# Pacing of the last batch's indirect row scatters on the GpSimd queue in the middle stage

A Trainium2 kernel in raw Bass, reviewed for correctness before it was run.

## The reference

~~~python
import numpy as np
import jax
import jax.numpy as jnp
def _softmax(x, axis=-1):
    return jax.nn.softmax(x, axis=axis)
def _gelu(x):
    return jax.nn.gelu(x, approximate=True)
def _silu(x):
    return jax.nn.silu(x)
def _sigmoid(x):
    return jax.nn.sigmoid(x)
def _layernorm(x, axis=-1, eps=1e-05):
    m = jnp.mean(x, axis=axis, keepdims=True)
    v = jnp.var(x, axis=axis, keepdims=True)
    return (x - m) / jnp.sqrt(v + eps)
def _scatter_add(tgt, idx, src, axis=0):
    return tgt.at[idx].add(src)
def _segment_sum(src, seg, n):
    return jax.ops.segment_sum(src, seg, n)
kernel_name = 'mk_conv_attn_hybrid_d2_conv_nchw512_r4_80571e'
def setup_inputs(seed: int=0):
    np.random.seed(seed)
    _w = jnp.asarray
    def _rec_inputs():
        import jax
        import jax.numpy as jnp
        _gk = jax.random.key(seed)
        x = -0.0002928 + 1 * jax.random.normal(jax.random.fold_in(_gk, 1), (8, 128, 32, 32), jnp.float32)
        return x
    x = _rec_inputs()
    def _L0_conv_setup():
        import jax, jax.numpy as jnp
        import numpy as np
        NUM_HEADS = 8
        HEAD_DIM = 16
        SCALE = HEAD_DIM ** (-0.5)
        key = jax.random.key(seed)
        k_x, k_wp, k_bp, k_wo, k_bo = jax.random.split(key, 5)
        C = 128
        inner = NUM_HEADS * HEAD_DIM
        return {'x': jax.random.normal(k_x, (8, C, 32, 32), dtype=jnp.float32), 'w_proj': jax.random.normal(k_wp, (C, 3 * inner), dtype=jnp.float32) * C ** (-0.5), 'b_proj': jax.random.normal(k_bp, (3 * inner,), dtype=jnp.float32) * 0.02, 'w_out': jax.random.normal(k_wo, (inner, C), dtype=jnp.float32) * inner ** (-0.5), 'b_out': jax.random.normal(k_bo, (C,), dtype=jnp.float32) * 0.02}
    _L0_conv_all = _L0_conv_setup()
    _L0_conv_in = {k: v for k, v in _L0_conv_all.items() if k in ('w_proj', 'b_proj', 'w_out', 'b_out')}
    del _L0_conv_all
    def _L1_attn_setup():
        import jax, jax.numpy as jnp
        import numpy as np
        Q_THRESH = 0.25
        K_THRESH = 0.25
        V_THRESH = 0.3
        MASK_THRESH = 0.1
        NEG_INF = -1000000000.0
        def _spike(u, threshold):
            return (u >= threshold).astype(u.dtype)
        key = jax.random.key(seed)
        k1, k2, k3, k4 = jax.random.split(key, 4)
        B, L, D = (4, 1024, 128)
        x_seq = jax.random.normal(k1, (B, L, D), dtype=jnp.float32)
        Wq = jax.random.normal(k2, (D, D), dtype=jnp.float32) / np.sqrt(D)
        Wk = jax.random.normal(k3, (D, D), dtype=jnp.float32) / np.sqrt(D)
        Wv = jax.random.normal(k4, (D, D), dtype=jnp.float32) / np.sqrt(D)
        return {'x_seq': x_seq, 'Wq': Wq, 'Wk': Wk, 'Wv': Wv}
    _L1_attn_all = _L1_attn_setup()
    _L1_attn_in = {k: v for k, v in _L1_attn_all.items() if k in ('Wq', 'Wk', 'Wv')}
    del _L1_attn_all
    def _L1_ffn_setup():
        import jax, jax.numpy as jnp
        import numpy as np
        E, D, H = (8, 128, 512)
        B, N = (8, 128)
        key = jax.random.key(seed)
        ks = jax.random.split(key, 4)
        def init(k, shape, fan_in):
            return jax.random.normal(k, shape, jnp.float32) * (1.0 / np.sqrt(fan_in))
        return {'x': jax.random.normal(ks[0], (B, N, D), jnp.float32), 'Wr': init(ks[1], (D, E), D), 'br': jnp.zeros((E,), jnp.float32), 'W1': init(ks[2], (E, D, H), D), 'b1': jnp.zeros((E, H), jnp.float32), 'W2': init(ks[3], (E, H, D), H), 'b2': jnp.zeros((E, D), jnp.float32)}
    _L1_ffn_all = _L1_ffn_setup()
    _L1_ffn_in = {k: v for k, v in _L1_ffn_all.items() if k in ('Wr', 'br', 'W1', 'b1', 'W2', 'b2')}
    del _L1_ffn_all
    return {'x': x, 'L0_conv_w_proj': _L0_conv_in['w_proj'], 'L0_conv_b_proj': _L0_conv_in['b_proj'], 'L0_conv_w_out': _L0_conv_in['w_out'], 'L0_conv_b_out': _L0_conv_in['b_out'], 'L1_attn_Wq': _L1_attn_in['Wq'], 'L1_attn_Wk': _L1_attn_in['Wk'], 'L1_attn_Wv': _L1_attn_in['Wv'], 'L1_ffn_Wr': _L1_ffn_in['Wr'], 'L1_ffn_br': _L1_ffn_in['br'], 'L1_ffn_W1': _L1_ffn_in['W1'], 'L1_ffn_b1': _L1_ffn_in['b1'], 'L1_ffn_W2': _L1_ffn_in['W2'], 'L1_ffn_b2': _L1_ffn_in['b2']}
def reference(x, L0_conv_w_proj, L0_conv_b_proj, L0_conv_w_out, L0_conv_b_out, L1_attn_Wq, L1_attn_Wk, L1_attn_Wv, L1_ffn_Wr, L1_ffn_br, L1_ffn_W1, L1_ffn_b1, L1_ffn_W2, L1_ffn_b2):
    import jax
    import jax.numpy as jnp
    def _L0_conv_ref(x, w_proj, b_proj, w_out, b_out):
        import jax, jax.numpy as jnp
        import numpy as np
        NUM_HEADS = 8
        HEAD_DIM = 16
        SCALE = HEAD_DIM ** (-0.5)
        B, C, H, W = x.shape
        N = H * W
        tokens = x.reshape(B, C, N).transpose(0, 2, 1)
        qkv = (tokens @ w_proj + b_proj).reshape(B, N, NUM_HEADS, 3 * HEAD_DIM)
        q, k, v = jnp.split(qkv, 3, axis=-1)
        attn = jnp.einsum('bihd,bjhd->bijh', q, k) * SCALE
        attn = jax.nn.softmax(attn, axis=2)
        res = jnp.einsum('bijh,bjhd->bihd', attn, v).reshape(B, N, NUM_HEADS * HEAD_DIM)
        out = res @ w_out + b_out + tokens
        return out.transpose(0, 2, 1).reshape(B, C, H, W)
    def _L1_attn_ref(x_seq, Wq, Wk, Wv):
        import jax, jax.numpy as jnp
        import numpy as np
        Q_THRESH = 0.25
        K_THRESH = 0.25
        V_THRESH = 0.3
        MASK_THRESH = 0.1
        NEG_INF = -1000000000.0
        def _spike(u, threshold):
            return (u >= threshold).astype(u.dtype)
        B, L, D = x_seq.shape
        u_q = jnp.einsum('bld,ed->ble', x_seq, Wq)
        u_k = jnp.einsum('bld,ed->ble', x_seq, Wk)
        u_v = jnp.einsum('bld,ed->ble', x_seq, Wv)
        s_q = _spike(u_q, Q_THRESH)
        s_k = _spike(u_k, K_THRESH)
        s_v = _spike(u_v, V_THRESH)
        score = jnp.einsum('bld,bmd->blm', s_q, s_k)
        causal = jnp.triu(jnp.ones((L, L), dtype=bool), k=1)
        score = jnp.where(causal, NEG_INF, score)
        router_mask = (score > MASK_THRESH).astype(x_seq.dtype)
        out_spike = jnp.einsum('blm,bmd->bld', router_mask, s_v)
        return out_spike
    def _L1_ffn_ref(x, Wr, br, W1, b1, W2, b2):
        import jax, jax.numpy as jnp
        import numpy as np
        E, D, H = (8, 128, 512)
        B, N = (8, 128)
        b, n, d = x.shape
        xt = x.reshape(-1, d)
        route_prob = jax.nn.softmax(xt.astype(jnp.float32) @ Wr + br, axis=-1)
        routes = jnp.argmax(route_prob, axis=-1)
        p_max = jnp.max(route_prob, axis=-1)
        def expert_step(acc, inp):
            w1, bb1, w2, bb2, e = inp
            h = jax.nn.gelu(xt @ w1 + bb1, approximate=False)
            y = h @ w2 + bb2
            return (acc + y * (routes == e)[:, None].astype(y.dtype), None)
        out, _ = jax.lax.scan(expert_step, jnp.zeros_like(xt), (W1, b1, W2, b2, jnp.arange(E)))
        out = out * (p_max / jax.lax.stop_gradient(p_max))[:, None]
        return out.reshape(b, n, d)
    def _gn(v, G=32, eps=1e-05):
        B_, C_, H_, W_ = v.shape
        g = v.reshape(B_, G, C_ // G, H_, W_)
        m = jnp.mean(g, axis=(2, 3, 4), keepdims=True)
        s = jnp.var(g, axis=(2, 3, 4), keepdims=True)
        return ((g - m) / jnp.sqrt(s + eps)).reshape(v.shape)
    def _ln_c(v, eps=1e-06):
        m = jnp.mean(v, axis=1, keepdims=True)
        s = jnp.var(v, axis=1, keepdims=True)
        return (v - m) / jnp.sqrt(s + eps)
    def _ln_t(v, eps=1e-05):
        m = jnp.mean(v, axis=-1, keepdims=True)
        s = jnp.var(v, axis=-1, keepdims=True)
        return (v - m) / jnp.sqrt(s + eps)
    def _to_tokens(v):
        B_, C_, H_, W_ = v.shape
        return v.reshape(B_, C_, H_ * W_).transpose(0, 2, 1)
    def _from_tokens(t, like):
        B_, C_, H_, W_ = like.shape
        return t.transpose(0, 2, 1).reshape(B_, C_, H_, W_)
    x = _L0_conv_ref(x, L0_conv_w_proj, L0_conv_b_proj, L0_conv_w_out, L0_conv_b_out)
    t = _to_tokens(x)
    t = t + _L1_attn_ref(_ln_t(t), L1_attn_Wq, L1_attn_Wk, L1_attn_Wv)
    t = t + _L1_ffn_ref(_ln_t(t), L1_ffn_Wr, L1_ffn_br, L1_ffn_W1, L1_ffn_b1, L1_ffn_W2, L1_ffn_b2)
    x = _from_tokens(t, x)
    return x
_drawn_inputs = setup_inputs
def setup_inputs(seed=0):
    import zlib
    import numpy as np
    out = dict(_drawn_inputs(seed))
    spreads = {'L1_ffn_br': (0.0, 0.8), 'L1_ffn_b1': (0.0, 2.0), 'L1_ffn_b2': (0.0, 2.0)}
    factors = {'L1_ffn_Wr': 8.0, 'L1_ffn_W1': 8.0, 'L1_ffn_W2': 8.0}
    for name, (base, spread) in spreads.items():
        noise = np.random.default_rng([zlib.crc32(name.encode()), seed]).standard_normal(out[name].shape)
        drawn = base * np.exp(spread * noise) if base else spread * noise
        out[name] = jnp.asarray(drawn.astype(out[name].dtype))
    for name, factor in factors.items():
        out[name] = (out[name] * factor).astype(out[name].dtype)
    return out
~~~

## The kernel before

This version passed the check below.

Parts that the change does not touch are left out, as marked.

~~~python
import concourse.bass as bass
from concourse import mybir
from contextlib import ExitStack
F32 = mybir.dt.float32
BF16 = mybir.dt.bfloat16
I32 = mybir.dt.int32
U32 = mybir.dt.uint32
ALU = mybir.AluOpType
ACT = mybir.ActivationFunctionType
AX = mybir.AxisListType
B, C, N = 8, 128, 1024
HEADS, DH = 8, 16
G = 2
HG = HEADS // G
GROWS = HG * DH
P = 128
KT = N // P
HALF = N // 2
TILES = B * KT
QK_SCALE = DH ** -0.5
Q_THRESH, K_THRESH, V_THRESH, MASK_THRESH = 0.25, 0.25, 0.3, 0.1
LN_EPS = 1e-5
E, HID = 8, 512
HC = HID // P
PARTS = 3
RUN_A = (0, 0, 3)
RUNS_B = [(0, 1, 2), (0, 2, 1)]
A, BB = 0, 64
RUN_ROWS = DH * 3
MROWS = 2
STEPS = UNITS = B * G
QB = HG * KT // 2
STACK_BUFS, TWIN_BUFS = 3, 2
STACK_DMAS, TWIN_DMAS = 9, 6
LEAD_DMAS = 4
BLOCKS = 2 * KT
S_BANKS, M_BANKS = 4, 3
S_KINDS = ("score", "proj", "v", "bias", "back", "mturn", "out")
M_KINDS = ("max", "oturn")
PROBS = 4
COPY_AT = (KT, 0)
AHEAD_FIRST, AHEAD_MAX = 22, 26
OUTS = 4
ROUNDS = ((0, 4), (1, 5), (2, 0), (3, 1), (4, 2), (5, 3))
# ... lines 45 to 117 left out
ORDER = job_order()
USES = [use for job in ORDER for use in begun_by(job)]
S_USE = {use: n for n, use in enumerate(u for u in USES if u[0] in S_KINDS)}
M_USE = {use: n for n, use in enumerate(u for u in USES if u[0] in M_KINDS)}
# ... lines 122 to 130 left out
FILL = fill_counts()
# ... lines 132 to 144 left out
def attention_kernel(nc, sb, psum, sem, x, w_proj, b_proj, w_out, b_out, t_all, mv, ident, identb, parts_dram,
# ... lines 146 to 210 left out
    N_CONST = 4
    PARTS_DMAS = 2 * G
    PUT_DMAS = (2, 3, 2)
# ... lines 214 to 227 left out
    RUNS_AT_A = [(A, *RUN_A)]
    RUNS_AT_B = [(BB, *RUNS_B[0]), (BB + 2 * DH, *RUNS_B[1])]
    RUNS_TWIN = [(0, *RUNS_B[0]), (2 * DH, *RUNS_B[1])]
# ... lines 231 to 691 left out
RING = 7
MASKS = [(m, lo, min(lo + HALF, N)) for m in range(KT) for lo in range((m + 1) * P, N, HALF)]
SCORES = [("mask", i) for i in range(4)] + [("diag", 0)] + [("mask", i) for i in range(4, 7)] + [("diag", 1)]
SCORES += [("mask", i) for i in range(7, len(MASKS))]
ROW = C + 1
REGION = (TILES + 1) * P
SLOTS = TILES + E - 1
FILLERS = E + SLOTS - TILES
# ... lines 700 to 718 left out
    if r >= 1:
        jobs += [("turn2", r - 1, j) for j in range(2)]
    if 0 <= r < B:
        jobs.append(("count", r, 1))
    if r >= 1:
        jobs.append(("logit", r - 1, None))
    if r == B:
        jobs.append(("sum", r - 1, None))
    return jobs
STAGE = [("turn", 0, j) for j in range(2)]
STAGE += [job for r in range(-1, B + 1) for job in round_jobs(r)]
IN_RING = [job for job in STAGE if job[0] not in ("logit", "sum")]
PLACE = {job: n for n, job in enumerate(IN_RING)}
def taker(job):
    return "dve" if job[0] in ("spike", "spike_v", "diag", "count") else "act"
def taken_counts():
    done, counts = {"act": 0, "dve": 0}, {}
    for job in IN_RING:
        done[taker(job)] += 1
        counts[job] = done[taker(job)]
    return counts
TAKEN = taken_counts()
def paces(r):
    jobs = [job for job in round_jobs(r) if job in PLACE]
    return [jobs[k * len(jobs) // KT] for k in range(KT)]
POOL_Z, DVE_Z2 = 4, 4
def scalar_z(b):
    return (KT - POOL_Z) * (b == 2) + (KT * (b - 1) - POOL_Z) * (b > 2)
def middle_stage(nc, sb, psum, sem, w_raw, s_raw, wr, br, t_all, z_all, mv, var1, rstd1, power, z,
                 ident, rows_in, tails, p_max, gain, slot_expert,
                  slot_start, slot_row, tail_row, s_sent, s_tail, s_table, load_weights):
    w_t = sb("w_t", [P, 3, C], F32)
    w_r = sb("w_r", [P, E], F32)
    b_r = sb("b_r", [1, KT, E], F32)
    one_row = sb("one_row", [1, P], F32)
    shift1 = sb("shift1", [P, TILES], F32)
    stats = sb("stats", [P, KT, 6], F32)
    mv2 = sb("mv2", [P, TILES, 2], F32)
    var2 = sb("var2", [P, TILES], F32)
    rstd2 = sb("rstd2", [P, TILES], F32)
    shift2 = sb("shift2", [P, TILES], F32)
    zt = [sb(f"zt{i}", [P, N], F32) for i in range(2)]
    zt2 = [sb(f"zt2_{i}", [P, N], F32) for i in range(2)]
    spikes = [[sb(f"spikes{i}{s}", [P, N], BF16) for s in range(2)] for i in range(2)]
    spikes_v = [sb(f"spikes_v{i}", [P, KT, C], BF16) for i in range(2)]
    diag = [sb(f"diag{i}", [P, KT, P], BF16) for i in range(2)]
    mask = [sb(f"mask{i}", [P, KT, N], BF16) for i in range(2)]
    causal = sb("causal", [P, P], BF16)
    before = sb("before", [P, P], BF16)
    ones = sb("ones", [P, P], BF16)
    rank = sb("rank", [P, E], F32)
    chosen = [sb(f"chosen{i}", [P, KT + 1, E], BF16) for i in range(2)]
    logit = sb("logit", [P, KT, E], F32)
    prob = sb("prob", [P, KT, E], F32)
    work = sb("work", [P, KT, E], F32)
    place = sb("place", [P, KT, E], F32)
    above = sb("above", [P, KT, E], F32)
    own = sb("own", [P, KT, E], F32)
    col = [sb(f"col{i}", [P, KT], F32) for i in range(5)]
    run = [sb(f"run{i}", [P, E], F32) for i in range(2)]
    pos = sb("pos", [P, TILES], U32)
    region = sb("region", [P, E], F32)
    n_e = sb("n_e", [P, E], I32)
    tiles_i = sb("tiles_i", [P, E], I32)
    tiles_e = sb("tiles_e", [P, E], F32)
    end_e = sb("end_e", [P, E], F32)
    gap_e = sb("gap_e", [P, E], F32)
    ones_e = sb("ones_e", [P, E], F32)
    slot_no = sb("slot_no", [P, SLOTS], F32)
    slot_f = sb("slot_f", [P, SLOTS], F32)
    past = sb("past", [P, SLOTS, E], F32)
    bank = [psum(f"bank{i}", [P, HALF], F32) for i in range(RING)]
    ps_small = psum("ps_small", [P, HALF], F32)
    ps_logit = ps_small[:, 0:KT * E]
    ps_sum = ps_small[:, KT * E:(2 * KT + 1) * E]
    s_w = sem("m_w")
    s_c = sem("m_c")
    s_cut = sem("m_cut")
    s_wt = sem("m_wt")
    s_wc = sem("m_wc")
    s_var1 = sem("m_var1")
    s_rstd1 = sem("m_rstd1")
    s_shift1 = sem("m_shift1")
    s_za = sem("m_za")
    s_zp = sem("m_zp")
    s_fill = sem("m_fill")
    s_taken = {"act": sem("m_act"), "dve": sem("m_dve")}
    s_stat = sem("m_stat")
    s_aggr = sem("m_aggr")
    s_var2 = sem("m_var2")
    s_rstd2 = sem("m_rstd2")
    s_shift2 = sem("m_shift2")
    s_z2d = sem("m_z2d")
    s_z2a = sem("m_z2a")
    s_logit = sem("m_logit")
    s_less = sem("m_less")
    s_exp = sem("m_exp")
    s_chosen = sem("m_chosen")
    s_sum = sem("m_sum")
    s_pos = sem("m_pos")
    s_v = sem("m_v")
    N_CONST = 11
    LAST = slice((B - 1) * KT, B * KT)
    def wait_filled(eng, job):
        eng.wait_ge(s_fill, PLACE[job] + 1)
    def wait_taken(eng, job):
        eng.wait_ge(s_taken[taker(job)], TAKEN[job])
    def bank_of(job):
        return bank[PLACE[job] % RING]
    def sync(sp):
        sp.dma_start(w_r[:, :], wr).then_inc(s_w, 16)
        sp.dma_start(b_r[:, :, :], br.unsqueeze(0).unsqueeze(0).broadcast_to([1, KT, E])).then_inc(s_w, 16)
        load_weights(sp)
        sp.wait_ge(s_cut, 4)
        sp.dma_start(rows_in[E * REGION:E * REGION + (FILLERS - E) * P, :].rearrange("(i p) c -> p i c", p=P),
                     tails[:, E:FILLERS, :]).then_inc(s_tail, 16)
        for e in range(E):
            sp.wait_ge(s_pos, B + 1)
            row = sp.value_load(tail_row[0:1, e:e + 1], min_val=0, max_val=E * REGION - P)
            sp.dma_start(rows_in[bass.ds(row, P), :], tails[:, e, :]).then_inc(s_tail, 16)
    def gpsimd(pool):
        def fill(ap, value):
            pool.memset(ap, value).then_inc(s_c, 1)
        def count_up(ap, pattern, base, channel):
            pool.iota(ap, pattern, base=base, channel_multiplier=channel,
                      allow_small_or_imprecise_dtypes=True).then_inc(s_c, 1)
        fill(causal[:, :], 1.0)
        fill(before[:, :], 1.0)
        fill(one_row[:, :], 1.0)
        pool.wait_ge(s_c, 3)
        pool.affine_select(out=causal[:, :], in_=causal[:, :], compare_op=ALU.is_ge, fill=0.0, base=0,
                           pattern=[[1, P]], channel_multiplier=-1).then_inc(s_cut, 1)
        pool.affine_select(out=before[:, :], in_=before[:, :], compare_op=ALU.is_gt, fill=0.0, base=0,
                           pattern=[[1, P]], channel_multiplier=-1).then_inc(s_cut, 1)
        def z_of(b):
            wait_filled(pool, ("turn", b - 2, 0))
            for k in range(POOL_Z):
                t = b * KT + k
                pool.tensor_scalar(z[b % 2][:, k, :], t_all[:, t, :], mv[:, t:t + 1, 0], rstd1[:, t:t + 1],
                                   ALU.subtract, ALU.mult).then_inc(s_zp, 1)
        def scatter(b, k):
            t = b * KT + k
            if k == 0:
                pool.wait_ge(s_pos, b + 1)
                pool.wait_ge(s_z2d, (b + 1) * DVE_Z2)
                pool.wait_ge(s_z2a, (b + 1) * (KT - DVE_Z2))
            pool.indirect_dma_start(rows_in, bass.IndirectOffsetOnAxis(ap=pos[:, t:t + 1], axis=0),
                                    z_all[:, t, :], None).then_inc(s_sent, 16)
        def inverse_root(b):
            cols = slice(b * KT, (b + 1) * KT)
            pool.wait_ge(s_var2, b + 1)
            pool.tensor_tensor(rstd2[:, cols], var2[:, cols], power[:, cols], ALU.pow).then_inc(s_rstd2, 1)
        pool.wait_ge(s_var1, 1)
        pool.tensor_tensor(rstd1[:, LAST], var1[:, LAST], power[:, LAST], ALU.pow).then_inc(s_rstd1, 1)
        z_of(2)
        fill(ones[:, :], 1.0)
        fill(ones_e[:, :], 1.0)
        for i in range(2):
            fill(chosen[i][:, KT, :], 0.0)
        count_up(rank[:, :], [[-1, E]], E, 0)
        count_up(region[:, :], [[REGION, E]], 0, 0)
        count_up(slot_no[:, :], [[1, SLOTS]], 0, 0)
        count_up(z_all[:, :, C].bitcast(I32).rearrange("p (n q) -> p n q", q=KT), [[N, B], [1, KT]], 0, KT)
        pool.memset(tails[:, :, :], 0.0).then_inc(s_cut, 1)
        pool.wait_ge(s_cut, 3)
        pool.iota(tails[:, :, C].bitcast(I32), [[P, FILLERS]], base=B * N, channel_multiplier=1,
                  allow_small_or_imprecise_dtypes=True).then_inc(s_cut, 1)
        pool.wait_ge(s_c, N_CONST)
        for r in range(1, B):
            for k, job in enumerate(paces(r)):
                if k == 2:
                    inverse_root(r - 1)
                if k < 4 and r >= 3:
                    wait_filled(pool, job)
                    scatter(r - 3, k + 4)
                if k >= 4 and r >= 2:
                    wait_filled(pool, job)
                    scatter(r - 2, k - 4)
        wait_filled(pool, ("count", B - 1, 1))
        scatter(B - 3, 4)
        pool.wait_ge(s_chosen, B - 1)
        scatter(B - 3, 5)
        inverse_root(B - 1)
        scatter(B - 3, 6)
        scatter(B - 3, 7)
        wait_filled(pool, ("turn2", B - 1, 0))
        scatter(B - 2, 0)
        wait_filled(pool, ("turn2", B - 1, 1))
        scatter(B - 2, 1)
        wait_taken(pool, ("turn2", B - 1, 1))
        scatter(B - 2, 2)
        scatter(B - 2, 3)
        pool.wait_ge(s_logit, B)
        scatter(B - 2, 4)
        pool.wait_ge(s_exp, B)
        scatter(B - 2, 5)
        pool.wait_ge(s_chosen, B)
        scatter(B - 2, 6)
        scatter(B - 2, 7)
        for k in range(KT):
            scatter(B - 1, k)
    def tensor(pe):
        def weights():
            pe.wait_ge(s_raw, 48)
            for n in range(3):
                mm = pe.transpose(bank[RING - 1][:, n * C:(n + 1) * C], w_raw[:, n, :], ident[:, :])
            mm.then_inc(s_wt, 1)
            pe.wait_ge(s_wc, 1)
        def free_bank(job):
            n = PLACE[job]
            if n >= RING:
                wait_taken(pe, IN_RING[n - RING])
            return bank_of(job)
        def turn(job):
            _, b, j = job
            if b == 2 and j == 0:
                pe.wait_ge(s_zp, POOL_Z)
            elif b >= 2:
                pe.wait_ge(s_za, scalar_z(b) - 4 * (1 - j))
            out = free_bank(job)
            for q in range(4):
                mm = pe.transpose(out[:, q * P:(q + 1) * P], z[b % 2][:, j * 4 + q, :], ident[:, :])
            mm.then_inc(s_fill, 1)
        def turn2(job):
            _, b, j = job
            pe.wait_ge((s_z2d, s_z2a)[j], (b + 1) * 4)
            out = free_bank(job)
            for q in range(4):
                mm = pe.transpose(out[:, q * P:(q + 1) * P], z_all[:, b * KT + j * 4 + q, 0:C], ident[:, :])
            mm.then_inc(s_fill, 1)
        def spike(job):
            _, b, (s, half) = job
            wait_taken(pe, ("turn", b, half))
            out = free_bank(job)
            pe.matmul(out[:, :], w_t[:, s, :], zt[b % 2][:, half * HALF:(half + 1) * HALF],
                      start=True, stop=True).then_inc(s_fill, 1)
        def spike_v(job):
            _, b, j = job
            out = free_bank(job)
            for q in range(4):
                tok = j * 4 + q
                mm = pe.matmul(out[:, q * C:(q + 1) * C], zt[b % 2][:, tok * P:(tok + 1) * P], w_t[:, 2, :],
                               start=True, stop=True)
            mm.then_inc(s_fill, 1)
        def score(job):
            _, b, i = job
            m, lo, hi = MASKS[i]
            if i == 0:
                for s in range(2):
                    for half in range(2):
                        wait_taken(pe, ("spike", b, (s, half)))
            out = free_bank(job)
            pe.matmul(out[:, 0:hi - lo], spikes[b % 2][1][:, m * P:(m + 1) * P], spikes[b % 2][0][:, lo:hi],
                      start=True, stop=True).then_inc(s_fill, 1)
        def on_diagonal(job):
            _, b, j = job
            if j == 0:
                for s in range(2):
                    for half in range(2):
                        wait_taken(pe, ("spike", b, (s, half)))
            out = free_bank(job)
            for q in range(4):
                cols = slice((j * 4 + q) * P, (j * 4 + q + 1) * P)
                mm = pe.matmul(out[:, q * P:(q + 1) * P], spikes[b % 2][1][:, cols], spikes[b % 2][0][:, cols],
                               start=True, stop=True)
            mm.then_inc(s_fill, 1)
        def count(job):
            _, b, j = job
            wait_taken(pe, ("diag", b, j))
            wait_taken(pe, ("mask", b, (4, len(MASKS) - 1)[j]))
            wait_taken(pe, ("spike_v", b, j))
            out = free_bank(job)
            for q in range(4):
                l = j * 4 + q
                for m in range(l + 1):
                    keys = diag[b % 2][:, l, :] if m == l else mask[b % 2][:, m, l * P:(l + 1) * P]
                    mm = pe.matmul(out[:, q * C:(q + 1) * C], keys, spikes_v[b % 2][:, m, :],
                                   start=(m == 0), stop=(m == l))
            mm.then_inc(s_fill, 1)
        def logits(b):
            if b:
                pe.wait_ge(s_less, b)
                pe.wait_ge(s_pos, b)
            out = ps_logit
            pe.matmul(out[:, :], one_row[:, :], b_r[:, :, :].rearrange("o k e -> o (k e)"), start=True, stop=False)
            for j in range(2):
                wait_taken(pe, ("turn2", b, j))
            for k in range(KT):
                mm = pe.matmul(out[:, k * E:(k + 1) * E], zt2[b % 2][:, k * P:(k + 1) * P], w_r[:, :],
                               start=False, stop=(k == KT - 1))
            mm.then_inc(s_logit, 1)
        def sums(b):
            pe.wait_ge(s_chosen, b + 1)
            if b:
                pe.wait_ge(s_pos, b)
            flat = chosen[b % 2][:, :, :].rearrange("p t e -> p (t e)")
            out = ps_sum
            pe.matmul(out[:, :], before[:, :], flat, start=True, stop=False)
            for d in range(1, KT + 1):
                mm = pe.matmul(out[:, d * E:(KT + 1) * E], ones[:, :], flat[:, 0:(KT + 1 - d) * E],
                               start=False, stop=(d == KT))
            mm.then_inc(s_sum, 1)
        do = {"turn": turn, "turn2": turn2, "spike": spike, "spike_v": spike_v, "mask": score, "diag": on_diagonal, "count": count}
        for job in STAGE:
            kind, b, _ = job
            if kind == "logit":
                if b == 0:
                    pe.wait_ge(s_w, 32)
                    pe.wait_ge(s_c, 3)
                logits(b)
            elif kind == "sum":
                if b == 0:
                    pe.wait_ge(s_c, N_CONST)
                    pe.wait_ge(s_cut, 2)
                sums(b)
            else:
                do[kind](job)
                if job == ("turn", 0, 1):
                    weights()
    def scalar(act):
        def turned(job, to, last):
            _, b, j = job
            wait_filled(act, job)
            if b >= 2:
                last(b - 2)
            act.activation(to[b % 2][:, j * HALF:(j + 1) * HALF], bank_of(job)[:, :],
                           ACT.Copy).then_inc(s_taken["act"], 1)
        def masked(job):
            _, b, i = job
            m, lo, hi = MASKS[i]
            if b >= 2 and i == 0:
                for j in range(2):
                    wait_filled(act, ("count", b - 2, j))
            wait_filled(act, job)
            act.activation(mask[b % 2][:, m, lo:hi], bank_of(job)[:, 0:hi - lo],
                           ACT.Sign).then_inc(s_taken["act"], 1)
        def z_of(b, k):
            t = b * KT + k
            act.activation(z[b % 2][:, k, :], t_all[:, t, :], ACT.Identity, bias=shift1[:, t:t + 1],
                           scale=rstd1[:, t:t + 1]).then_inc(s_za, 1)
        def z2_of(b):
            act.wait_ge(s_shift2, b + 1)
            for t in range(b * KT + DVE_Z2, (b + 1) * KT):
                act.activation(z_all[:, t, 0:C], t_all[:, t, :], ACT.Identity, bias=shift2[:, t:t + 1],
                               scale=rstd2[:, t:t + 1]).then_inc(s_z2a, 1)
        def exp(b):
            act.wait_ge(s_less, b + 1)
            act.activation(prob[:, :, :], logit[:, :, :], ACT.Exp).then_inc(s_exp, 1)
        def weights():
            act.wait_ge(s_wt, 1)
            act.activation(w_t[:, :, :], bank[RING - 1][:, 0:3 * C].rearrange("p (n c) -> p n c", n=3),
                           ACT.Copy).then_inc(s_wc, 1)
        for job in STAGE:
            kind, b, args = job
            if kind == "mask":
                masked(job)
                if b + 3 < B and args < KT:
                    if args == 0:
                        wait_filled(act, ("turn", b + 1, 1))
                        if b + 3 == B - 1:
                            act.wait_ge(s_shift1, 2)
                    z_of(b + 3, args)
                if b and args == len(MASKS) - 1:
                    z2_of(b - 1)
            elif kind == "turn":
                turned(job, zt, lambda back: wait_filled(act, ("spike_v", back, 1)))
                if job == ("turn", 0, 1):
                    weights()
                    act.wait_ge(s_shift1, 1)
                    for k in range(POOL_Z, KT):
                        z_of(2, k)
            elif kind == "turn2":
                if job == ("turn2", B - 1, 0):
                    z2_of(b)
                turned(job, zt2, lambda back: act.wait_ge(s_logit, back + 1))
            elif kind == "logit":
                exp(b)
    def vector(dve):
        steps = [0]
        def step(instruction, beside=lambda: None):
            steps[0] += 1
            instruction.then_inc(s_v, 1)
            beside()
            dve.wait_ge(s_v, steps[0])
        def over_e(column):
            return column.unsqueeze(2).broadcast_to([P, KT, E])
        def over_t(row):
            return row.unsqueeze(1).broadcast_to([P, KT, E])
        def taken(instruction):
            instruction.then_inc(s_taken["dve"], 1)
        def spiked(job):
            _, b, (s, half) = job
            if b >= 2 and s == 0 and half == 0:
                wait_filled(dve, ("mask", b - 2, len(MASKS) - 1))
                wait_filled(dve, ("diag", b - 2, 1))
            wait_filled(dve, job)
            taken(dve.tensor_scalar(spikes[b % 2][s][:, half * HALF:(half + 1) * HALF], bank_of(job)[:, :],
                                    (Q_THRESH, K_THRESH)[s], None, ALU.is_ge))
        def spiked_v(job):
            _, b, j = job
            if b >= 2:
# ... lines 1120 to 1260 left out
def expert_stage(nc, sb, sem, bank, zt2, all_taken, weights, s_ew, s_sent, s_tail, s_table, s_told, ident, slot_expert, slot_start,
# ... lines 1262 to 1264 left out
    X_RING, Y_RING = 8, 4
# ... lines 1266 to 1280 left out
    GROUP = 24
# ... lines 1282 to 1285 left out
    def sync(sp):
        regs = [sp.alloc_register(f"row{k}") for k in range(GROUP)]
        sp.wait_ge(s_table, 2)
        for s0, n in groups():
            sp.load(regs[0:n], slot_row[0:1, s0:s0 + n])
            row = [sp.snap(regs[j], min_val=0, max_val=E * REGION + (FILLERS - E - 1) * P) for j in range(n)]
            if s0 == 0:
                sp.wait_ge(s_sent, 16 * TILES)
                sp.wait_ge(s_tail, 16 * (E + 1))
            for j in range(n):
# ... lines 1296 to 1391 left out
def result_stage(nc, sb, sem, bank, zt, all_up, z_all, t_all, gain, ident, rows_tok, s_told, out):
    RINGS, Y_RING = 4, 4
    ps = bank[0:RINGS]
    LOADS = [(0, KT // 2), (KT // 2, KT // 2)] + [(b * KT, KT) for b in range(1, B)]
# ... lines 1396 to 1446 left out
def build(nc, x, w_proj, b_proj, w_out, b_out, wq, wk, wv, wr, br, w1, b1, w2, b2, out):
    rows_in = nc.dram_tensor("rows_in", [E * REGION + (FILLERS - E) * P, ROW], F32).ap()
    rows_tok = nc.dram_tensor("rows_tok", [B * N + FILLERS * P, C], F32).ap()
    parts_dram = nc.dram_tensor("parts_dram", [2, 2, G, 3, GROWS, N], BF16).ap()
    def allocators(ctx):
        return (lambda n, s, d: ctx.enter_context(nc.sbuf_tensor(n, s, d)),
                lambda n, s, d: ctx.enter_context(nc.psum_tensor(n, s, d)),
                lambda n: ctx.enter_context(nc.semaphore(n)))
    with ExitStack() as top:
# ... lines 1456 to 1496 left out
        s_ew = sem("e_w")
        s_sent = sem("e_sent")
        s_tail = sem("e_tail")
        s_table = sem("e_table")
# ... lines 1501 to 1507 left out
        with ExitStack() as ctx:
            sb, psum, sem = allocators(ctx)
            middle, bank, zt, zt2, all_taken = middle_stage(nc, sb, psum, sem, w_raw, s_raw, wr, br, t_all, z_all, mv_a,
                                                   var1, rstd1, power, z, ident,
                                                   rows_in, tails, p_max, gain, slot_expert, slot_start, slot_row, tail_row,
                                                   s_sent, s_tail, s_table, load_weights)
            expert, all_up = expert_stage(nc, sb, sem, bank, zt2, all_taken, (w1_sb, b1_sb, w2_sb, b2_sb), s_ew, s_sent, s_tail,
                                          s_table, s_told, ident, slot_expert, slot_start, slot_row, rows_in, rows_tok)
            result = result_stage(nc, sb, sem, bank, zt, all_up, z_all, t_all, gain, ident, rows_tok, s_told, out)
# ... lines 1517 to 1541 left out
_INS = ['x', 'L0_conv_w_proj', 'L0_conv_b_proj', 'L0_conv_w_out', 'L0_conv_b_out', 'L1_attn_Wq', 'L1_attn_Wk',
        'L1_attn_Wv', 'L1_ffn_Wr', 'L1_ffn_br', 'L1_ffn_W1', 'L1_ffn_b1', 'L1_ffn_W2', 'L1_ffn_b2']
def kernel(**inputs):
# ... lines 1545 to 1549 left out
    for name in _INS:
# ... lines 1551 to 1554 left out
        args.append(nc.dram_tensor(f"in_{name}", a.shape, mybir.dt.from_np(a.dtype), kind="ExternalInput").ap())
    args.append(nc.dram_tensor("out_0", (B, C, N), F32, kind="ExternalOutput").ap())
# ... lines 1557 to 1560 left out
~~~

## The change

The last batch has no later round of matrix work whose progress could pace its eight row scatters, so the GpSimd engine would otherwise issue them back to back. The change paces them by the scatters' own completion semaphore `s_sent`. Before tiles 0, 3 and 6 of the last batch the engine waits until all but one of the scatters issued so far have landed. This keeps the number of indirect DMAs in flight small while leaving one to overlap with the next issue.

~~~diff
--- before.py
+++ after.py
@@ -915,8 +915,10 @@
         pool.wait_ge(s_chosen, B)
         scatter(B - 2, 6)
         scatter(B - 2, 7)
         for k in range(KT):
+            if k in (0, 3, 6):
+                pool.wait_ge(s_sent, 16 * ((B - 1) * KT + k - 1))
             scatter(B - 1, k)
     def tensor(pe):
         def weights():
             pe.wait_ge(s_raw, 48)
~~~

## The check

The check is the build for the chip, then a run in the instruction-level simulator with its race detector on. The run must end, and the outputs must be finite and agree with the reference within bounds. The ways it can end:

A. it passes
B. a data race: two accesses to the same memory (SBUF, PSUM or DRAM) that nothing orders, a PSUM bank conflict among them
C. a semaphore race: a wait that different increments can meet, or an increment or clear that is not ordered with a wait and can change what the wait sees
D. deadlock or hang: instructions wait on each other for ever, whether the build finds the cycle, the simulator stops, or the run times out
E. NaN or inf turns up in an output or on the way
F. wrong values: finite, but they differ from the reference by more than the check allows
G. a read of memory that was never written or still holds another tile's data, or an access out of bounds
H. the build refuses the kernel: no space, an operand or instruction that the hardware rules do not allow, or a check of the builder such as low-precision accumulation
I. the chip stops the program with an error

## The review, before the run

The change adds three waits on the GpSimd stream. It adds no memory access, shape, dtype or arithmetic. What can break is the meaning of the `s_sent` counts and progress.

**Increments of `s_sent`.** In the code shown, only `scatter` raises it, by 16 per `pool.indirect_dma_start(...)`.
- The paced loop issues tiles 4..7 of batches 0 to 4 (`scatter(r - 3, k + 4)`, r = 3..7). It also issues tiles 0..3 of batches 0 to 5 (`scatter(r - 2, k - 4)`, r = 2..7).
- The tail issues tiles 4..7 of batch 5 and all of batch 6.
- That makes 20 + 24 + 4 + 8 = 56 scatters before the last loop, or 896 when all have landed.

**The new waits.**
- k = 0 asks for 16 * (56 - 1) = 880, with 56 scatters issued (896 possible).
- k = 3 asks for 16 * 58 = 928, with 59 issued (944 possible).
- k = 6 asks for 16 * 61 = 976, with 62 issued (992 possible).

**Progress.** Each threshold is 16 below what has already been issued ahead of it. The DMAs wait for nothing further once issued. No other visible engine code must run after these waits for the scatters to land. The final `sp.wait_ge(s_sent, 16 * TILES)` still asks for 1024, which 64 scatters supply. No deadlock is found.

**Which increments meet the wait.** This place deserves the least trust. No earlier wait shown observes `s_sent`, so at k = 0 nothing orders any of the 56 scatters' completions. The value 880 can be reached with any one of them outstanding. It can also be reached with several partly landed, because each DMA's 16 counts come from 16 engines that finish independently.

The Trainium skill's page "DMA: Bandwidth & Descriptors" says that completion is not in order and that two in-flight DMAs sharing a semaphore make an intermediate count ambiguous. It advises one semaphore per in-flight slot. Issue from one GpSimd queue therefore does not select the first 55. The waits at 928 and 976 repeat the pattern with one scatter of slack.

The DMA waits visible elsewhere use the full issued count, among them `pe.wait_ge(s_w, 32)` after two loads, `sp.wait_ge(s_tail, 16 * (E + 1))` after nine stores, and `16 * TILES` on `s_sent`. Partial waits on `s_za` or `s_fill` are different, since each is raised by one compute engine in program order. The new waits are the first visible ones to name a strict subset of outstanding DMAs. A detector that checks semaphores should object even though no data depends on the subset.

**Data on the scatter path.** `pos` and `z_all` are still covered at k = 0 by `s_pos >= b + 1`, `s_z2d` and `s_z2a`. Tiles 1..7 follow in the same stream. Readers of `rows_in` still wait for the full `s_sent` and `s_tail`. The new waits release no buffer, so an early pass cannot corrupt a value. Found safe.

**PSUM, SBUF and slots.** No bank, ring index or tile is touched. Found safe.

**Build rules.** A wait on the issuing engine for its own DMA semaphore is ordinary, and 976 is below the 1024 already in use. Found safe.

**Numerics and uninitialised reads.** Unchanged from the version that passed.

The remaining doubt is whether the detector treats scatters on one software queue as completing in issue order. If it does, 880 means the first 55 and the version passes with the same values.

Chances:
A 0.25
B 0.02
C 0.68
D 0.02
E 0.00
F 0.01
G 0.01
H 0.01
I 0.00

Forecast: C

## The result

The version failed with a semaphore race.

~~~text
SemaphoreRace: Pool (I-16613) waits for semaphore $152 e_sent >= 880, which can be met by Pool (I-16364) (incremented it to 16), Pool (I-16368) (incremented it to 32), Pool (I-16372) (incremented it to 48), Pool (I-16376) (incremented it to 64), Pool (I-16380) (incremented it to 80), Pool (I-16384) (incremented it to 96), Pool (I-16390) (incremented it to 112), Pool (I-16394) (incremented it to 128), Pool (I-16401) (incremented it to 144), Pool (I-16405) (incremented it to 160), Pool (I-16409) (incremented it to 176), Pool (I-16413) (incremented it to 192), Pool (I-16417) (incremented it to 208), Pool (I-16421) (incremented it to 224), Pool (I-16427) (incremented it to 240), Pool (I-16431) (incremented it to 256), Pool (I-16438) (incremented it to 272), Pool (I-16442) (incremented it to 288), Pool (I-16446) (incremented it to 304), Pool (I-16450) (incremented it to 320), Pool (I-16454) (incremented it to 336), Pool (I-16458) (incremented it to 352), Pool (I-16464) (incremented it to 368), Pool (I-16468) (incremented it to 384), Pool (I-16475) (incremented it to 400), Pool (I-16479) (incremented it to 416), Pool (I-16483) (incremented it to 432), Pool (I-16487) (incremented it to 448), Pool (I-16491) (incremented it to 464), Pool (I-16495) (incremented it to 480), Pool (I-16501) ( [cut]
~~~

## The repair

A later version passed the same check. Against the failing version:

~~~diff
--- before.py
+++ after.py
@@ -910,20 +910,20 @@
         scatter(B - 2, 3)
         pool.wait_ge(s_logit, B)
         scatter(B - 2, 4)
         pool.wait_ge(s_exp, B)
         scatter(B - 2, 5)
         pool.wait_ge(s_chosen, B)
         scatter(B - 2, 6)
         scatter(B - 2, 7)
         for k in range(KT):
-            if k in (0, 3, 6):
-                pool.wait_ge(s_sent, 16 * ((B - 1) * KT + k - 1))
+            if k % 4 == 0:
+                pool.wait_ge(s_sent, 16 * ((B - 1) * KT + k))
             scatter(B - 1, k)
     def tensor(pe):
         def weights():
             pe.wait_ge(s_raw, 48)
             for n in range(3):
                 mm = pe.transpose(bank[RING - 1][:, n * C:(n + 1) * C], w_raw[:, n, :], ident[:, :])
             mm.then_inc(s_wt, 1)
             pe.wait_ge(s_wc, 1)
         def free_bank(job):
~~~

## Why

The fault is in the two added lines: `if k in (0, 3, 6):` followed by `pool.wait_ge(s_sent, 16 * ((B - 1) * KT + k - 1))`. With B = 8 and KT = 8 the thresholds are 880, 928 and 976.

Count what is issued before the first of these waits. The paced loop runs `scatter(r - 3, k + 4)` for r = 3 to 7, which gives 20 scatters. It runs `scatter(r - 2, k - 4)` for r = 2 to 7, which gives 24. The tail adds four scatters of batch B - 3 and eight of batch B - 2. That makes 56, each raising `s_sent` by 16 through `.then_inc(s_sent, 16)`, so 896 is possible when the Pool stream reaches the wait for 880.

The wait therefore asks for 55 completions out of 56. No earlier wait on `s_sent` appears in the GpSimd code, so nothing orders any of those 56 completions among themselves. Any 55 can reach 880, as can a mixture of partly finished transfers. The tool reports the ambiguity: the wait for `e_sent >= 880` "can be met by" a list of Pool instructions that starts at "incremented it to 16" and climbs in steps of 16. The values it prints rise in issue order in that run, but the checker does not take issue order on one queue as a guarantee of completion order. The list is cut after its thirtieth full entry, so the printed text does not show all of its members.

The same arithmetic applies to the other two waits: 928 with 59 scatters issued, and 976 with 62 issued. The run stopped at the first, so no run shows these two being reported.

The repair changes the threshold to `pool.wait_ge(s_sent, 16 * ((B - 1) * KT + k))`. At k = 0 this is 896, with exactly 56 scatters issued. At k = 4 it is 960, with exactly 60 issued. Later scatters sit behind the wait in the same stream and cannot contribute. Each threshold can be met only when every issued scatter has delivered its whole increment, so only one set of increments meets it. Dropping the `- 1` is what removes the race. It is a cure rather than a silencing, because the wait now has one meaning: everything issued so far has landed.

The other changed line, `if k % 4 == 0:`, replaces three waits by two and sets how many scatters may run between drains. By the counting it has nothing to do with the race. Keeping `k in (0, 3, 6)` with thresholds 896, 944 and 992 should also satisfy the checker; this was not run. The price of a full drain is that no scatter overlaps the issue of the next one at the wait. Keeping one in flight without ambiguity could use separate semaphores for separate slots, also not run.

The final reader was never at fault. `sp.wait_ge(s_sent, 16 * TILES)` asks for 1024, the sum of all 64 scatters.

## On a chip

On the code shown only the checker objects: the ambiguous waits release no buffer, and the expert stage still waits for the full 16 * TILES before it reads `rows_in`, so the values should be right (not run on a chip). The ambiguity itself is real, since the Trainium skill's page "DMA: Bandwidth & Descriptors" says that DMAs in flight on one semaphore can fill each other's count, so the same wait used to guard data could let stale bytes through.

## The review in hindsight

The review named the cause and the right letter. The deciding step was to count the scatters issued ahead of the wait (56, so 896 possible) and set that beside the threshold: "It can also be reached with several partly landed" and "Issue from one GpSimd queue therefore does not select the first 55."

The comparison with `s_w`, `s_tail` and the final `s_sent` wait was also sound: each of those asks for the full issued count, and the repair brings the new waits to the same form. The review rightly kept the harmless data path apart from the meaning of the semaphore.

Its stated doubt was whether one software queue counts as completing in issue order. The tool message settles that for this checker: it does not. No real flaw was found.

## What to carry to other kernels

When a change adds a wait on a semaphore that several DMAs raise, count the increments, from every engine, that may be issued before the wait is met, and compare the sum with the threshold. If the threshold is below the sum and no earlier wait or explicit drain has pinned down which DMAs make up that count, different completions can meet it, even when all come from one queue and the wait only paces. Wait for the full issued count, or give each in-flight slot its own semaphore as the Trainium skill's DMA page advises.
